# A change to a kernel

A Trainium2 kernel in raw Bass. Each change is traced through the code before it is run; then its result is given, and at the end why.

## The inputs

From the reference program:

~~~python
kernel_name = 'mk_seq_preln_d1_jaxref_r4_9b5737'
~~~

The reference program's inputs, by name, type and shape:

~~~text
L0_attn_x: float32 [8, 1024, 256]
L0_attn_mem: float32 [64, 256]
L0_attn_wq: float32 [256, 256]
L0_attn_wk: float32 [256, 256]
L0_attn_wv: float32 [256, 256]
L0_attn_wo: float32 [256, 256]
L0_attn_w1: float32 [1024, 256]
L0_attn_b1: float32 [1024]
L0_attn_w2: float32 [256, 1024]
L0_attn_b2: float32 [256]
L0_attn_lin1: float32 [256, 256]
L0_attn_lin2: float32 [256, 256]
L0_attn_alpha: float32 []
L0_attn_theta: float32 []
L0_ffn_gate_w: float32 [8, 256]
L0_ffn_gate_b: float32 [8]
L0_ffn_W1: float32 [8, 256, 1024]
L0_ffn_b1: float32 [8, 1024]
L0_ffn_W2: float32 [8, 1024, 256]
L0_ffn_b2: float32 [8, 256]
~~~

## The kernel

This version passes the check below. Parts that the changes do not touch are left out, as marked.

~~~python
import numpy as np
import concourse.bass as bass
from concourse import mybir
from concourse.alu_op_type import AluOpType as ALU
from contextlib import ExitStack
F32 = mybir.dt.float32
F32R = mybir.dt.float32r
BF16 = mybir.dt.bfloat16
I32 = mybir.dt.int32
U16 = mybir.dt.uint16
ACTF = mybir.ActivationFunctionType
AX = mybir.AxisListType
P = 128
B, S, D = 8, 1024, 256
# ... lines 15 to 18 left out
NBLK = NT // P
GRP = 4
NGRP = NBLK // GRP
NPAIR = NBLK // 2
KC = D // P
HC = HID // P
E, TOPK = 8, 2
ROUTED = 4 * 512
CAP = -(-5 * ROUTED * TOPK // (4 * E))
NSLOT = E * CAP
# ... lines 29 to 33 left out
T = GRP * P
SIZES = [GRP] * (NBLK // GRP)
NCH = len(SIZES)
# ... lines 37 to 59 left out
    def at(self, *key):
        n = self.count.get(key if len(key) > 1 else key[0], 0)
        return self.sem, self.base + n * self.step if n else 0
# ... lines 63 to 68 left out
        self.engine, self.seen = engine, {}
    def wait_ge(self, sem, value):
        if value > self.seen.get(sem.num, 0):
            self.engine.wait_ge(sem, value)
            self.seen[sem.num] = value
# ... lines 74 to 157 left out
def attention_phase(nc, io, sems, shared, next_xT, next_b1, oT_out):
    with ExitStack() as ctx:
        made = []
        def sb(name, shape, dt=F32):
            return ctx.enter_context(nc.sbuf_tensor(name, shape, dt))
        def ps(name, shape, dt=F32):
            return ctx.enter_context(nc.psum_tensor(name, shape, dt))
        def signal(name, events, step=1):
            made.append(Signal(sems, name, events, step))
            return made[-1]
# ... lines 168 to 171 left out
        ident, masks = sb("a_ident", [P, P]), sb("a_masks", [P, 3, 2 * P])
# ... lines 173 to 197 left out
        ps_s = ps("ps_scores", [P, 2, 2, 2 * P])
        ps_pt = ps("ps_probT", [P, 2, HEADS, P])
        ps_av = ps("ps_av", [P, KC, 2 * P])
        ps_p = [ps(f"ps_proj{i}", [P, GRP * P]) for i in range(3)]
# ... lines 202 to 204 left out
        use = bank_order()
# ... lines 206 to 258 left out
        def last_bank(c2):
            return ps_av[:, 0] if c2 == 0 else ps_s[:, 1, 0]
# ... lines 261 to 268 left out
        def tensor(e):
            pe = Engine(e)
            def transpose_x(G, h):
# ... lines 272 to 279 left out
                for k in range(KC):
                    for j in range(n):
                        i = e.transpose(ps_x[:, k, j * P:(j + 1) * P], xn[s][:, 2 * h + j, k * P:(k + 1) * P], ident[:])
# ... lines 283 to 316 left out
            def scores(g):
# ... lines 318 to 322 left out
                for c2 in range(2):
                    for n in range(3):
                        for half in range(2):
                            r = slice(half * DH, (half + 1) * DH)
                            i = e.matmul(ps_s[:, half, c2], q_slot(G, n == 0)[r, c2, qc],
                                         (kl if n == 1 else kh)[par][r, c2, kcols], start=n == 0, stop=n == 2)
                i.then_inc(*score_done(g))
            def transpose_p(g):
# ... lines 331 to 333 left out
                for kb in range(2):
                    for h in range(HEADS):
                        i = e.transpose(ps_pt[:, kb, h], p[:, h, kb * P:(kb + 1) * P], ident[:])
# ... lines 337 to 363 left out
            def keep_busy(n):
                pe.wait_ge(*top_made.at(last))
                ones = w["wq"][0]
                for _ in range(n):
                    e.matmul(ps_s[:, 0].rearrange("p a b -> p (a b)"), ones[:, 0, 0:P], ones[:].rearrange("p k d -> p (k d)"),
# ... lines 369 to 498 left out
        def vector(e):
            dve = Engine(e)
            def norm_stats(G, part):
                s, src = G % 2, x_g[G % 2]
# ... lines 503 to 505 left out
                for j in js:
                    i = e.bn_stats(stats[s][:, j], src[:, j])
# ... lines 508 to 513 left out
                if part:
                    dve.wait_ge(*aggr_made.at(G, 1))
                    dve.wait_ge(*rstd_made.at(G - 2))
                    e.tensor_scalar(rstd[s][:, 0], mv[s][:, :, 1], EPS, None, ALU.add).then_inc(*var_made(G))
            def norm_apply(G, part):
                s, src = G % 2, x_g[G % 2]
# ... lines 520 to 522 left out
                for j in range(2 * part, 2 * part + 2):
                    i = e.tensor_scalar(xn[s][:, j], src[:, j], mv[s][:, j, 0:1], rstd[s][:, 1, j:j + 1],
# ... lines 525 to 553 left out
            def maxima(g):
# ... lines 555 to 559 left out
                for h in range(HEADS):
                    i = e.tensor_tensor_reduce(
                        out=p[:, h], in0=ps_s[:, h % 2, h // 2], in1=masks[:, mask], scale=1.0, scalar=-3.0e38,
                        op0=ALU.add, op1=ALU.max, accum_out=sm[:, 0, h:h + 1])
# ... lines 564 to 678 left out
        def sync(e):
# ... lines 680 to 702 left out
            e.dma_start(ident[:], io["ident"]).then_inc(*ident_in(0))
# ... lines 704 to 754 left out
class Routed:
    def __init__(self, sb, sems):
        self.rows = [sb(f"xn2_{i}", [P, GRP, 2 * ROW], U16) for i in range(3)]
        self.slot = [sb(f"scatter_rows{i}", [P, TOPK, GRP], I32) for i in range(2)]
        self.ident = sb("r_ident", [P, P])
        self.w2 = sb("r_w2_h", [P, HC, D], F32R), sb("r_w2_l", [P, HC, D], F32R)
        self.out = [[Signal(sems, f"rows_out{k}{i}", [(C, j) for C in range(i, NCH, 3) for j in range(SIZES[C])], 16, new=True)
                     for i in range(3)] for k in range(TOPK)]
    def tails(self, C):
        return self.rows[C % 3][:, :, 2 * D:].bitcast(F32)
    def landed(self, k, C):
        return self.out[k][C % 3].at(C, SIZES[C] - 1) if C >= 0 else (self.out[k][0].sem, 0)
    def scatter(self, e, io, k, C):
        for j in range(SIZES[C]):
# ... lines 769 to 795 left out
def chunk_blocks(C):
    return slice(sum(SIZES[:C]), sum(SIZES[:C + 1]))
def chunk_pairs(C):
    return [(h, chunk_blocks(C).start // 2 + h) for h in range(SIZES[C] // 2)]
def final_pair(C):
    return SIZES[C] // 2 - 1
def parts_of(C):
    return [slice(0, 2), slice(2, 4)] if C == NCH - 1 else [slice(0, GRP)]
def final_part(C):
    return C, len(parts_of(C)) - 1
# ... lines 806 to 811 left out
def gradient_phase(nc, io, sems, shared, halves, g1, g2, b1n, b2n, first_xT, b1_in, oT_out, chunk_in):
    with ExitStack() as ctx:
        made = []
        def sb(name, shape, dt=F32):
            return ctx.enter_context(nc.sbuf_tensor(name, shape, dt))
        def ps(name, shape, dt=F32):
            return ctx.enter_context(nc.psum_tensor(name, shape, dt))
        def signal(name, events, step=1):
            made.append(Signal(sems, name, events, step))
            return made[-1]
# ... lines 822 to 831 left out
        ident, row_scale, b2c = sb("g_ident", [P, P]), sb("mem_row_scale", [P, P]), sb("b2_col", [P, KC])
# ... lines 833 to 852 left out
        banks = [ps(f"g_bank{i}", [P, 512]) for i in range(8)]
# ... lines 854 to 920 left out
        def tensor(e):
# ... lines 922 to 931 left out
            def transpose_h(p, b):
                g = 2 * p + b
                for half in range(2):
# ... lines 935 to 938 left out
                    for k in range(4):
                        i = e.transpose(acc[:, k * P:(k + 1) * P], hf[g % 2][:, (4 * half + k) * P:(4 * half + k + 1) * P], ident[:])
# ... lines 941 to 954 left out
            def transpose_d(p):
# ... lines 956 to 958 left out
                for b in range(blocks_of(p)):
                    for m in range(KC):
                        i = e.transpose(acc[:, (2 * b + m) * P:(2 * b + m + 1) * P], dpf[:, m, block[b]], ident[:])
# ... lines 962 to 1046 left out
        def scalar(e):
# ... lines 1048 to 1101 left out
            def round_hT(p, b):
                g = 2 * p + b
                for half in range(2):
                    src = bank("hT", g, half)[:].rearrange("p (k t) -> p k t", k=4)
                    act.wait_ge(*hT_done.at(g, half))
                    act.wait_ge(*pred_done.at(p - 1))
                    e.activation(hTh[:, 4 * half:4 * half + 4, block[b]], src, ACTF.Copy).then_inc(*hT_high(g, half))
# ... lines 1109 to 1113 left out
            def round_dp(p):
                n = blocks_of(p)
                src = bank("dT", p)[:, 0:n * D].rearrange("p (b d) -> p b d", b=n)
                act.wait_ge(*dT_done.at(p))
                act.wait_ge(*g2_done.at(p - 1, 3))
                e.activation(dth[:, 0:n], src, ACTF.Copy).then_inc(*dp_high(p))
# ... lines 1120 to 1206 left out
        def vector(e):
# ... lines 1208 to 1219 left out
            def forward(p, b):
                g = 2 * p + b
                t, hfull = sp[g % 4], hf[g % 2]
                for i, hc in enumerate(cols):
# ... lines 1224 to 1233 left out
                    e.scalar_tensor_tensor(rest[g % 2][:, hc], bank("z", g, i)[:], 1.0, hfull[:, hc],
                                           ALU.add, ALU.subtract).then_inc(*rest_made(g, i))
# ... lines 1236 to 1238 left out
            def rest_hT(p, b):
                g = 2 * p + b
                for half in range(2):
                    ks = slice(4 * half, 4 * half + 4)
                    src = bank("hT", g, half)[:].rearrange("p (k t) -> p k t", k=4)
                    dve.wait_ge(*hT_high.at(g, half))
                    e.tensor_tensor(hTl[:, ks, block[b]], src, hTh[:, ks, block[b]], ALU.subtract).then_inc(*hT_low(g, half))
            def residual(p):
                s, N, acc = p % 2, blocks_of(p) * P, bank("pred", p)
                dve.wait_ge(*pred_done.at(p))
                dve.wait_ge(*b2_in.at(0))
                dve.wait_ge(*oT_in[s].at(p))
                dve.wait_ge(*dT_done.at(p - 1))
                dve.wait_ge(*dT_low.at(p - 1))
                for m in range(KC):
                    i = e.scalar_tensor_tensor(
                        dpf[:, m, 0:N], acc[:, m * 2 * P:m * 2 * P + N], b2c[:, m:m + 1], oT_f[s][:, m, 0:N],
                        ALU.add, ALU.subtract, accum_out=db2[:, m, p:p + 1])
                i.then_inc(*dp_made(p))
                if p == NPAIR:
                    dve.wait_ge(*dp_made.at(p))
                    dve.wait_ge(*scale_in.at(0))
                    for m in range(KC):
                        i = e.tensor_tensor(dpf[:, m, 0:N], dpf[:, m, 0:N], row_scale[:], ALU.mult)
                    i.then_inc(*mem_scaled(0))
                    dve.wait_ge(*mem_scaled.at(0))
                    for m in range(KC):
                        i = e.tensor_reduce(db2[:, m, p:p + 1], dpf[:, m, 0:N], AX.X, ALU.add)
                    i.then_inc(*mem_scaled(1))
# ... lines 1268 to 1271 left out
            def rest_dp(p):
                n = blocks_of(p)
                src = bank("dT", p)[:, 0:n * D].rearrange("p (b d) -> p b d", b=n)
                dve.wait_ge(*dp_high.at(p))
                e.tensor_tensor(dtl[:, 0:n], src, dth[:, 0:n], ALU.subtract).then_inc(*dp_low(p))
# ... lines 1277 to 1283 left out
            def add_w2(p, t):
# ... lines 1285 to 1288 left out
                e.tensor_tensor(dst, bank("g2", p, t)[:], dst, ALU.add).then_inc(*g2_added(p, t))
            def add_w1(p, t):
# ... lines 1291 to 1294 left out
                e.tensor_tensor(dst, bank("g1", p, t)[:], dst, ALU.add).then_inc(*g1_added(p, t))
            def fold(n):
# ... lines 1297 to 1300 left out
                e.scalar_tensor_tensor(gt, gt, rates[:, 3:4], old_sb[n], ALU.mult, ALU.add).then_inc(*folded(n))
            def final_w2(t):
# ... lines 1303 to 1305 left out
                e.scalar_tensor_tensor(dst, bank("g2", NPAIR, t)[:], rates[:, 3:4], dst, ALU.mult, ALU.add).then_inc(*g2_added(NPAIR, t))
            def final_w1(t):
# ... lines 1308 to 1310 left out
                e.scalar_tensor_tensor(dst, bank("g1", NPAIR, t)[:], rates[:, 3:4], dst, ALU.mult, ALU.add).then_inc(*g1_added(NPAIR, t))
# ... lines 1312 to 1321 left out
            def scale_biases():
                dve.wait_ge(*mem_scaled.at(1))
                e.tensor_reduce(b2n[:], db2[:], AX.X, ALU.add).then_inc(*b_made(0))
# ... lines 1325 to 1328 left out
                e.scalar_tensor_tensor(b2n[:], b2n[:], rates[:, 3:4], b2c[:], ALU.mult, ALU.add)
# ... lines 1330 to 1340 left out
            residual(0)
# ... lines 1342 to 1346 left out
            for p in range(1, PAIRS):
                g = 2 * p
                if p >= 2:
                    residual(p - 1)
# ... lines 1351 to 1363 left out
                if p == NPAIR:
                    dve.wait_ge(*rates_in.at(0))
                    e.tensor_scalar(rates[:, 2:3], rates[:, 0:1], -1.0, 1.0, ALU.mult, ALU.add).then_inc(*rate_made(0))
# ... lines 1367 to 1383 left out
            residual(NPAIR)
# ... lines 1385 to 1400 left out
            e.scalar_tensor_tensor(b1n[:], bank("sums")[:, 0:HC], rates[:, 3:4], b1c[:], ALU.mult, ALU.add)
# ... lines 1402 to 1405 left out
        def gpsimd(e):
# ... lines 1407 to 1424 left out
            def sum_dz(g):
# ... lines 1426 to 1429 left out
                e.tensor_tensor(dz_sum[:], dz_sum[:], sp[g % 4][:], ALU.add).then_inc(*dz_summed(g))
# ... lines 1431 to 1464 left out
        def sync(e):
# ... lines 1466 to 1484 left out
            e.dma_start(ident[:], io["ident"]).then_inc(*ident_in(0))
# ... lines 1486 to 1522 left out
            e.dma_start(old_sb[2], old[2][1]).then_inc(*old_in[2](0))
            sp_.wait_ge(*xT_low.at(NPAIR))
            load_chunk(e, io, shared, chunk_in, 0)
            sp_.wait_ge(*slope_made.at(TILES - 1))
            e.dma_start(old_sb[3], old[3][1]).then_inc(*old_in[3](0))
            sp_.wait_ge(*seeded.at(TILES - 1, 1))
            load_chunk(e, io, shared, chunk_in, 1)
        with nc.Block() as block_:
            block_.tensor(tensor)
            block_.scalar(scalar)
            block_.vector(vector)
# ... lines 1534 to 1539 stand in the diff
        out += [("gate2", C - 1, m) for m in range(KC) if C]
        out += [("gate1", C, m) for m in range(KC)] + [("om", C, m) for m in range(KC)]
    return out + [("gate2", NCH - 1, m) for m in range(KC)]
def merge_phase(nc, io, sems, shared, routed, halves, g1, g2, b1n, b2n, chunk_in, first_w1, first_w2):
    with ExitStack() as ctx:
        made = []
        def sb(name, shape, dt=F32):
            return ctx.enter_context(nc.sbuf_tensor(name, shape, dt))
        def ps(name, shape, dt=F32):
            return ctx.enter_context(nc.psum_tensor(name, shape, dt))
        def signal(name, events, step=1, new=False):
            made.append(Signal(sems, name, events, step, new))
            return made[-1]
# ... lines 1553 to 1556 left out
        gate, gate_b = sb("gate_w", [P, KC, E]), sb("gate_bias", [P, E])
        ident, before_f = routed.ident, sb("m_before_f", [P, P])
        earlier, ones = sb("m_before", [P, P], BF16), sb("m_ones", [P, P], BF16)
        experts = sb("expert_ids", [P, E])
        neg_half = sb("m_neg_half", [P, GRP])
        counts = sb("expert_counts", [P, TOPK, E])
        xT_f = [t[:].rearrange("p (k t) -> p k t", k=KC) for t in shared.xT]
        oT = [sb(f"m_oT{i}", [P, KC, T]) for i in range(2)]
        x_t = [t[:].rearrange("p (k t) -> p k t", k=KC) for t in shared.x]
        (xTh, oTh), (xTl, oTl) = ([t[:, i * KC * T:(i + 1) * KC * T].rearrange("p (k t) -> p k t", k=KC)
                                   for i in range(2)] for t in halves)
        sig = [sb(f"m_sig{i}", [P, T]) for i in range(NZ)]
        hf = [sb(f"m_hf{i}", [P, T]) for i in range(NZ)]
        hh, hl = sb("m_hh", [P, HC, T], F32R), sb("m_hl", [P, HC, T], F32R)
        om = sb("memT", [P, KC, T])
        omh, oml = (t[:, 2 * KC * D:2 * KC * D + KC * T].rearrange("p (k t) -> p k t", k=KC) for t in shared.keys)
        ga, gb = sb("gate1", [P, KC, T]), sb("gate2", [P, KC, T])
# ... lines 1574 to 1580 stand in the diff
        top, top_p = sb("router_top", [P, GRP, 8]), sb("router_top_p", [P, GRP, TOPK])
        spare = sb("m_spare", [P, 1])
        idx = sb("router_idx", [P, GRP, 8], mybir.dt.uint32)
        idf = sb("router_idf", [P, TOPK, GRP])
        hot = sb("router_hot", [P, GRP + 1, TOPK, E], BF16)
        pos_e, pos = sb("router_pos_e", [P, TOPK, GRP, E]), sb("router_pos", [P, TOPK, GRP])
        keep = sb("router_keep", [P, TOPK, GRP])
        slots, slots2 = sb("router_slot", [P, TOPK, GRP]), sb("router_slot2", [P, TOPK, GRP])
        sidx = routed.slot
# ... lines 1590 to 1598 stand in the diff
        kinds = {k: [u[1:] for u in use if u[0] == k] for k in ("gate1", "gate2", "om")}
        chunks = range(NCH)
        hidden_of = [(C, t) for C in chunks for t in range(HC)]
        own = [range(i, NCH, 2) for i in range(2)]
        n_hot = TOPK * E
        tails = [(C, n) for C in chunks for n in range(len(parts_of(C)))]
        gate_in, gate_b_in, ident_in, before_in, experts_in, tokens_in = (
            signal(f"m_{n}_in", [0], 16) for n in ("gate", "gate_b", "ident", "before", "experts", "tokens"))
        lin_in = [signal(f"lin_in{n}", [0], 16) for n in range(2)]
        oT_in = [signal(f"m_oT_in{i}", [(C, h) for C in own[i] for h, _ in chunk_pairs(C)], 16) for i in range(2)]
# ... lines 1609 to 1615 stand in the diff
        xT_low, oT_low = signal("m_xT_low", chunks[1:]), signal("m_oT_low", chunks)
        lin_low, w2_low = signal("lin_low", range(2)), signal("m_w2_low", range(2))
        om_low = signal("m_om_low", kinds["om"])
        term1 = signal("m_term1", chunks)
        x_added = signal("m_x_added", chunks)
        term2, merged = (signal(f"m_{n}", tails) for n in ("term2", "merged"))
        gate_centred = signal("gate_centred", [0])
        stat_made, aggr_made, var_made, x2_made, numbered = (
            signal(f"m_{n}", tails) for n in ("stat", "aggr", "var", "x2", "numbered"))
        lg_scaled, lg_made, lg_top = (signal(f"m_{n}", chunks) for n in ("lg_scaled", "lg", "lg_top"))
        shifted = signal("m_shifted", [(C, n) for C in chunks for n in range(2)])
        chosen = signal("m_chosen", [(C, n) for C in chunks for n in range(3)])
        weighed = signal("m_weighed", [(C, n) for C in chunks for n in range(3)])
        placed = signal("m_placed", [(C, n) for C in chunks for n in range(8)])
        earlier_made = signal("earlier_made", [0])
        sig_made, h_high = signal("m_sig_made", hidden_of), signal("m_h_high", hidden_of)
        xT_high, oT_high = signal("m_xT_high", chunks[1:]), signal("m_oT_high", chunks)
# ... lines 1633 to 1636 left out
        exp_made = signal("m_exp_made", chunks)
        x1_made, x2_split = (signal(f"m_{n}", tails) for n in ("x1_made", "x2_split"))
        const_set = signal("m_const_set", range(6))
        h_low = signal("m_h_low", [(C, t) for C, t in hidden_of if t < HC - 1])
        rstd_made = signal("m_rstd_made", tails)
# ... lines 1642 to 1656 left out
        def tensor(e):
            pe = Engine(e)
            def hidden(C, t):
                mc, N = slice(t * P, (t + 1) * P), SIZES[C] * P
# ... lines 1661 to 1664 left out
            def gate1(C):
                (wh, wl), N = lin[0], SIZES[C] * P
# ... lines 1667 to 1673 left out
            def gate2(C):
                (wh, wl), N = lin[1], SIZES[C] * P
# ... lines 1676 to 1692 left out
            def memory_out(C, m, half):
                mc, ks, N = slice(m * P, (m + 1) * P), range(4 * half, 4 * half + 4), SIZES[C] * P
# ... lines 1695 to 1699 left out
                i = matmul_split(e, bank("om", C, m)[:, 0:N], [(w2h[:, k, mc], w2l[:, k, mc]) for k in ks],
                                 [(hh[:, k, 0:N], hl[:, k, 0:N]) for k in ks], first=half == 0, last=half == 1)
                if half:
                    i.then_inc(*om_done(C, m))
            def residual(C, n):
                blocks = parts_of(C)[n]
                pe.wait_ge(*merged.at(C, n))
                pe.wait_ge(*ident_in.at(0))
                pe.wait_ge(*x1_made.at(*final_part(C - 1)))
                for j in range(blocks.start, blocks.stop):
# ... lines 1710 to 1715 stand in the diff
                for k in range(KC):
                    i = e.matmul(ps_l[:, 0:E], ones_f[:], gate[:, k], start=k == 0, stop=k == KC - 1)
                i.then_inc(*gate_summed(0))
            def router(C, n):
                blocks = parts_of(C)[n]
                pe.wait_ge(*merged.at(C, n))
                pe.wait_ge(*gate_centred.at(0))
                pe.wait_ge(*lg_scaled.at(C - 1))
                if C == NCH - 1:
                    pe.wait_ge(*placed.at(C - 1, 1))
                for j in range(blocks.start, blocks.stop):
                    for k in range(KC):
                        i = e.matmul(ps_l[:, j * E:(j + 1) * E], ga[:, k, j * P:(j + 1) * P], gate_c[:, k], start=k == 0, stop=k == KC - 1)
                i.then_inc(*logits_done(C, n))
            def dispatch(C):
                pe.wait_ge(*chosen.at(C, 2))
                pe.wait_ge(*earlier_made.at(0))
                pe.wait_ge(*const_set.at(5))
                pe.wait_ge(*lg_scaled.at(C))
                n = SIZES[C]
                out = ps_c[:, 0:(n + 1) * n_hot].rearrange("p (j x) -> p j x", x=n_hot)
                ones_of = hot[:].rearrange("p j k x -> p j (k x)")
                e.matmul(out, earlier[:], ones_of[:, 0:n + 1], start=True, stop=False)
                for i in range(n):
                    x = e.matmul(out[:, i + 1:], ones[:], ones_of[:, i:i + 1].broadcast_to([P, n - i, n_hot]), start=False, stop=i == n - 1)
                x.then_inc(*counts_done(C))
            for C in chunks:
                tail, sent = C >= 1, C >= 2
                hidden(C, 0)
                hidden(C, 1)
                if tail:
                    gate2(C - 1)
# ... lines 1748 to 1755 stand in the diff
                if sent:
                    dispatch(C - 2)
                memory_out(C, 0, 0)
                memory_out(C, 0, 1)
                memory_out(C, 1, 0)
                if C == NCH - 1:
                    dispatch(NCH - 2)
                memory_out(C, 1, 1)
            def keep_busy(n):
                for _ in range(n):
# ... lines 1766 to 1769 left out
            residual(NCH - 1, 0)
            router(NCH - 1, 0)
            residual(NCH - 1, 1)
            router(NCH - 1, 1)
# ... lines 1774 to 1776 left out
        def scalar(e):
            act = Engine(e)
            def hidden(C, t):
                r = (HC * C + t) % NZ
                act.wait_ge(*z_done.at(C, t))
                e.activation(sig[r][:, 0:SIZES[C] * P], ps_z[r][:, 0:SIZES[C] * P], ACTF.Sigmoid, bias=b1n[:, t:t + 1]).then_inc(*sig_made(C, t))
            def round_hidden(C, t):
                act.wait_ge(*h_made.at(C, t))
                act.wait_ge(*om_done.at(C - 1, 1))
                e.activation(hh[:, t, 0:SIZES[C] * P], hf[(HC * C + t) % NZ][:, 0:SIZES[C] * P], ACTF.Copy).then_inc(*h_high(C, t))
            def gate1(C, m):
                act.wait_ge(*merged_T.at(*final_part(C - 1)))
                act.wait_ge(*logits_done.at(*final_part(C - 1)))
                act.wait_ge(*gate1_done.at(C, m))
                e.activation(ga[:, m, 0:SIZES[C] * P], bank("gate1", C, m)[:, 0:SIZES[C] * P], ACTF.Sigmoid).then_inc(*gate1_made(C, m))
            def gate2_part(C, n):
                acc = part_bank(n)[:].rearrange("p (m t) -> p m t", m=KC)
                act.wait_ge(*merged.at(*final_part(C - 1)))
                act.wait_ge(*gate2_done.at(C, n))
                e.activation(gb[:, :, columns(parts_of(C)[n])], acc, ACTF.Sigmoid).then_inc(*gate2_made(C, n))
            def gate2(C):
                act.wait_ge(*merged.at(*final_part(C - 1)))
                for m in range(KC):
                    act.wait_ge(*gate2_done.at(C, m))
                    e.activation(gb[:, m, 0:SIZES[C] * P], bank("gate2", C, m)[:, 0:SIZES[C] * P], ACTF.Sigmoid).then_inc(*gate2_made(C, m))
            def memory_out(C, m):
                N, acc = SIZES[C] * P, bank("om", C, m)
                act.wait_ge(*om_done.at(C, m))
                if C < NCH - 1:
                    act.wait_ge(*term2.at(*final_part(C - 1)))
# ... lines 1807 to 1810 left out
            def round_xT(C):
                act.wait_ge(*chunk_in[C % 2].at(C, final_pair(C)))
                act.wait_ge(*z_done.at(C - 1, HC - 1))
                e.activation(xTh[:, :, 0:SIZES[C] * P], xT_f[C % 2][:, :, 0:SIZES[C] * P], ACTF.Copy).then_inc(*xT_high(C))
            def round_oT(C):
                act.wait_ge(*oT_in[C % 2].at(C, final_pair(C)))
                act.wait_ge(*gate1_done.at(C - 1, 1))
                e.activation(oTh[:, :, 0:SIZES[C] * P], oT[C % 2][:, :, 0:SIZES[C] * P], ACTF.Copy).then_inc(*oT_high(C))
            def round_lin(n):
                act.wait_ge(*lin_in[n].at(0))
                e.activation(lin[n][0][:], lin_f[n][:], ACTF.Copy).then_inc(*lin_high(n))
            def round_w2(k):
                r = slice(4 * k, 4 * k + 4)
                e.activation(w2h[:, r], g2[:, r], ACTF.Copy).then_inc(*w2_high(k))
            def copy_x1(C, n):
                s, blocks = C % 2, parts_of(C)[n]
                act.wait_ge(*merged_T.at(C, n))
                act.wait_ge(*x1_out[s].at(C - 2))
                if C < NCH - 1:
# ... lines 1830 to 1836 stand in the diff
                for k in range(TOPK):
                    act.wait_ge(*routed.landed(k, C - 3))
                e.activation(rows[C % 3][:, blocks, 0:2 * D].rearrange("p j (s n) -> p j s n", s=2),
                             x2[:, blocks].bitcast(U16).rearrange("p j (n s) -> p j s n", s=2), ACTF.Copy).then_inc(*x2_split(C, n))
            def exponent(C):
                act.wait_ge(*shifted.at(C, 1))
                act.wait_ge(*weighed.at(C - 1, 2))
                e.activation(pr[:, 0:SIZES[C]], below[:, 0:SIZES[C]], ACTF.Exp).then_inc(*exp_made(C))
            def load_sigmoid():
                act.wait_ge(*const_set.at(1))
                e.activation(spare[:], neg_half[:, 0:1], ACTF.Sigmoid)
            for C in chunks:
# ... lines 1849 to 1904 left out
        def vector(e):
            dve = Engine(e)
            def hidden(C, t):
# ... lines 1908 to 1910 left out
                N = SIZES[C] * P
                e.scalar_tensor_tensor(hf[r][:, 0:N], ps_z[r][:, 0:N], b1n[:, t:t + 1], sig[r][:, 0:N], ALU.add, ALU.mult).then_inc(*h_made(C, t))
            def rest_hidden(C, t):
                dve.wait_ge(*h_high.at(C, t))
                N = SIZES[C] * P
                e.tensor_tensor(hl[:, t, 0:N], hf[(HC * C + t) % NZ][:, 0:N], hh[:, t, 0:N], ALU.subtract).then_inc(*h_low_last(C))
            def first_term(C):
                dve.wait_ge(*gate1_made.at(C, 1))
                e.tensor_tensor(ga[:], ga[:], oT[C % 2][:], ALU.mult).then_inc(*term1(C))
            def add_x(C):
                dve.wait_ge(*term1.at(C))
                dve.wait_ge(*x_in[C % 2].at(C))
                e.tensor_tensor(ga[:], ga[:], x_t[C % 2][:], ALU.add).then_inc(*x_added(C))
            def second_term(C, n):
# ... lines 1925 to 1930 left out
                for m in range(KC):
                    i = e.scalar_tensor_tensor(gb[:, m, cols], bank("om", C, m)[:, cols], b2n[:, m:m + 1], gb[:, m, cols], ALU.add, ALU.mult)
                i.then_inc(*term2(C, n))
            def merge(C, n):
# ... lines 1935 to 1937 left out
                e.tensor_tensor(ga[:, :, cols], ga[:, :, cols], gb[:, :, cols], ALU.add).then_inc(*merged(C, n))
            def rest_om(C, m):
                N = SIZES[C] * P
# ... lines 1941 to 1943 left out
                else:
                    e.scalar_tensor_tensor(oml[:, m, 0:N], bank("om", C, m)[:, 0:N], b2n[:, m:m + 1], omh[:, m, 0:N],
                                           ALU.add, ALU.subtract).then_inc(*om_low(C, m))
            def rest_xT(C):
                dve.wait_ge(*xT_high.at(C))
                N = SIZES[C] * P
                e.tensor_tensor(xTl[:, :, 0:N], xT_f[C % 2][:, :, 0:N], xTh[:, :, 0:N], ALU.subtract).then_inc(*xT_low(C))
            def rest_oT(C):
                dve.wait_ge(*oT_high.at(C))
                N = SIZES[C] * P
# ... lines 1954 to 1961 left out
            def centre_gate():
                dve.wait_ge(*gate_summed.at(0))
                for k in range(KC):
                    i = e.scalar_tensor_tensor(gate_c[:, k], ps_l[:, 0:E], -1.0 / D, gate[:, k], ALU.mult, ALU.add)
                i.then_inc(*gate_centred(0))
            def sums(C):
                return x1[C % 2] if C < NCH - 1 else ps_r
            def norm_stats(C, n):
                y, blocks = sums(C), parts_of(C)[n]
                js = range(blocks.start, blocks.stop)
                dve.wait_ge(*(x1_made if C < NCH - 1 else merged_T).at(C, n))
                dve.wait_ge(*aggr_made.at(*final_part(C - 1)))
# ... lines 1974 to 1977 left out
                dve.wait_ge(*x2_made.at(*final_part(C - 1)))
# ... lines 1979 to 1982 left out
                dve.wait_ge(*rstd_made.at(*final_part(C - 1)))
                e.tensor_scalar(rstd[:, 0, blocks], mv[:, blocks, 1], EPS, None, ALU.add).then_inc(*var_made(C, n))
            def norm_apply(C, n):
                y, blocks = sums(C), parts_of(C)[n]
                dve.wait_ge(*rstd_made.at(C, n))
                dve.wait_ge(*x2_split.at(*final_part(C - 1)))
                for j in range(blocks.start, blocks.stop):
                    i = e.tensor_scalar(x2[:, j], y[:, j], mv[:, j, 0:1], rstd[:, 1, j:j + 1], ALU.subtract, ALU.mult)
                i.then_inc(*x2_made(C, n))
                for k in range(TOPK):
                    dve.wait_ge(*routed.landed(k, C - 3))
                dve.wait_ge(*tokens_in.at(0))
                dve.wait_ge(*const_set.at(3))
                e.tensor_copy(routed.tails(C)[:, blocks, 0], tokens[:, C * GRP + blocks.start:C * GRP + blocks.stop]).then_inc(*numbered(C, n))
# ... lines 1997 to 2006 stand in the diff
                e.tensor_tensor(lg[:, 0:n], lg[:, 0:n], gate_b[:].unsqueeze(1).broadcast_to(wide), ALU.add).then_inc(*lg_made(C))
                dve.wait_ge(*lg_made.at(C))
                dve.wait_ge(*shifted.at(C - 1, 1))
                for j in range(n):
                    i = e.max(top[:, j], lg[:, j])
                i.then_inc(*lg_top(C))
            def shift(C):
                n, best = SIZES[C], top[:, 0:SIZES[C], 0:1]
                dve.wait_ge(*lg_top.at(C))
                dve.wait_ge(*exp_made.at(C - 1))
                e.tensor_tensor(below[:, 0:n, 0:E], lg[:, 0:n], best.broadcast_to([P, n, E]), ALU.subtract).then_inc(*shifted(C, 0))
                e.tensor_tensor(below[:, 0:n, E:], top[:, 0:n, 0:TOPK], best.broadcast_to([P, n, TOPK]), ALU.subtract).then_inc(*shifted(C, 1))
            def weigh(C):
                n = SIZES[C]
                dve.wait_ge(*exp_made.at(C))
                e.tensor_reduce(sm[:, 0, 0:n], pr[:, 0:n, 0:E], AX.X, ALU.add).then_inc(*weighed(C, 0))
# ... lines 2023 to 2025 left out
                dve.wait_ge(*placed.at(C - 1, 7))
                e.tensor_tensor(top_p[:, 0:n], pr[:, 0:n, E:], sm[:, 1, 0:n].unsqueeze(2).broadcast_to([P, n, TOPK]),
                                ALU.mult).then_inc(*weighed(C, 2))
            def choose_experts(C):
                n, wide = SIZES[C], [P, SIZES[C], E]
                dve.wait_ge(*lg_top.at(C))
                for j in range(n):
                    i = e.max_index(idx[:, j], top[:, j], lg[:, j])
                i.then_inc(*chosen(C, 0))
                dve.wait_ge(*chosen.at(C, 0))
                dve.wait_ge(*placed.at(C - 1, 5))
                e.tensor_copy(idf[:, :, 0:n], idx[:, 0:n, 0:TOPK].rearrange("p j k -> p k j")).then_inc(*chosen(C, 1))
                dve.wait_ge(*chosen.at(C, 1))
                dve.wait_ge(*experts_in.at(0))
                dve.wait_ge(*counts_done.at(C - 1))
                dve.wait_ge(*placed.at(C - 1, 2))
# ... lines 2042 to 2044 left out
                i.then_inc(*chosen(C, 2))
            def dispatch(C):
                n, wide = SIZES[C], [P, SIZES[C], E]
                dve.wait_ge(*counts_done.at(C))
                dve.wait_ge(*const_set.at(2))
                dve.wait_ge(*placed.at(C - 1, 7))
                for k in range(TOPK):
                    src = ps_c[:, 0:n * n_hot].rearrange("p (j k x) -> p j k x", k=TOPK, x=E)[:, :, k]
                    i = e.tensor_tensor(pos_e[:, k, 0:n], src, counts[:, k].unsqueeze(1).broadcast_to(wide), ALU.add)
                i.then_inc(*placed(C, 0))
                dve.wait_ge(*placed.at(C, 0))
                e.tensor_tensor(counts[:], counts[:], ps_c[:, n * n_hot:(n + 1) * n_hot].rearrange("p (k x) -> p k x", x=E),
                                ALU.add).then_inc(*placed(C, 1))
                e.tensor_tensor(pos_e[:, :, 0:n], pos_e[:, :, 0:n], hot[:, 0:n].rearrange("p j k x -> p k j x"), ALU.mult).then_inc(*placed(C, 2))
                dve.wait_ge(*placed.at(C, 2))
                e.tensor_reduce(pos[:, :, 0:n], pos_e[:, :, 0:n], AX.X, ALU.add).then_inc(*placed(C, 3))
                dve.wait_ge(*placed.at(C, 3))
                e.tensor_scalar(keep[:, :, 0:n], pos[:, :, 0:n], float(CAP), None, ALU.is_lt).then_inc(*placed(C, 4))
                e.scalar_tensor_tensor(slots[:, :, 0:n], idf[:, :, 0:n], float(CAP), pos[:, :, 0:n], ALU.mult, ALU.add).then_inc(*placed(C, 5))
                dve.wait_ge(*placed.at(C, 4))
                e.tensor_scalar(slots2[:, :, 0:n], keep[:, :, 0:n], -OUTSIDE, OUTSIDE, ALU.mult, ALU.add).then_inc(*placed(C, 6))
                dve.wait_ge(*placed.at(C, 6))
                for k in range(TOPK):
                    dve.wait_ge(*routed.landed(k, C - 2))
                e.tensor_tensor(sidx[C % 2][:, :, 0:n], slots[:, :, 0:n], slots2[:, :, 0:n], ALU.add)
                dve.wait_ge(*const_set.at(3))
                dve.wait_ge(*weighed.at(C, 2))
                e.tensor_tensor(routed.tails(C)[:, 0:n, 1:1 + TOPK], top_p[:, 0:n],
                                keep[:, :, 0:n].rearrange("p k j -> p j k"), ALU.mult).then_inc(*placed(C, 7))
            for C in chunks:
# ... lines 2075 to 2093 left out
                hidden(C, 6)
                hidden(C, 7)
                if C == 0:
                    rest_w2(1)
                if sent:
                    choose_experts(C - 2)
                rest_hidden(C, 7)
                if C == 0:
                    rest_lin(1)
                    dve.wait_ge(*before_in.at(0))
                    e.tensor_copy(earlier[:], before_f[:]).then_inc(*earlier_made(0))
                    centre_gate()
                if tail:
                    norm_stats(C - 1, 0)
                if sent:
                    dispatch(C - 2)
                if tail:
                    router(C - 1)
                    shift(C - 1)
                if C == NCH - 1:
                    choose_experts(C - 1)
                if tail:
                    norm_apply(C - 1, 0)
                if C + 1 < NCH:
                    rest_xT(C + 1)
                rest_om(C, 0)
# ... lines 2120 to 2135 left out
            router(NCH - 1)
# ... lines 2137 to 2143 left out
        def gpsimd(e):
            pool = Engine(e)
            def rest_hidden(C, t):
                pool.wait_ge(*h_high.at(C, t))
                N = SIZES[C] * P
# ... lines 2149 to 2154 left out
            def scatter(C, k):
                pool.wait_ge(*placed.at(C, 7))
                pool.wait_ge(*numbered.at(*final_part(C)))
                pool.wait_ge(*x2_split.at(*final_part(C)))
# ... lines 2159 to 2162 left out
            for C in range(3):
                i = e.memset(routed.tails(C), 0.0)
            i.then_inc(*const_set(3))
            e.memset(ones_f[:], 1.0).then_inc(*const_set(4))
            e.memset(hot[:, GRP], 0.0).then_inc(*const_set(5))
            for C in chunks:
# ... lines 2169 to 2179 left out
        def sync(e):
            sp = Engine(e)
            def load_oT(C):
                sp.wait_ge(*merged.at(*final_part(C - 2)))
                for h, pair in chunk_pairs(C):
                    e.dma_start(oT[C % 2][:, :, 2 * h * P:(2 * h + 2) * P], io["oT_d"][pair]).then_inc(*oT_in[C % 2](C, h))
            def load_x(C):
                sp.wait_ge(*x_added.at(C - 2))
                e.dma_start(x_t[C % 2], io["xT"][C]).then_inc(*x_in[C % 2](C))
            def store_x1(C):
                sp.wait_ge(*x1_made.at(*final_part(C)))
                e.dma_start(x1_v[:, chunk_blocks(C)], x1[C % 2][:, 0:SIZES[C]]).then_inc(*x1_out[C % 2](C))
# ... lines 2192 to 2197 stand in the diff
            e.dma_start(experts[:], io["experts"]).then_inc(*experts_in(0))
            e.dma_start(tokens[:], io["tokens"]).then_inc(*tokens_in(0))
            for n, k in enumerate(("lin1", "lin2")):
                e.dma_start(lin_f[n][:], io[k + "T"].rearrange("(c p) n -> p c n", p=P)).then_inc(*lin_in[n](0))
            for C in chunks:
                if C + 1 < NCH:
                    load_oT(C + 1)
                if C >= 1:
                    store_x1(C - 1)
                if C + 1 < NCH:
# ... lines 2208 to 2225 left out
ROUNDS = TOPK * E
def expert_phase(nc, io, sems, shared, routed, s1, s2, w1_in, w2_in):
    with ExitStack() as ctx:
        made = []
        def sb(name, shape, dt=F32):
            return ctx.enter_context(nc.sbuf_tensor(name, shape, dt))
        def ps(name, shape, dt=F32):
            return ctx.enter_context(nc.psum_tensor(name, shape, dt))
        def signal(name, events, step=1, new=False):
            made.append(Signal(sems, name, events, step, new))
            return made[-1]
        ident, b1 = routed.ident, sb("e_b1", [P, E, HC])
        b2 = sb("e_b2", [P, E, D])
# ... lines 2239 to 2253 left out
        ps_z = [ps(f"e_ps_z{i}", [P, 2, 512]) for i in range(2)]
        ps_x = ps("e_ps_x", [P, 4 * D])
        ps_y = [ps(f"e_ps_y{i}", [P, 512]) for i in range(2)]
# ... lines 2257 to 2290 left out
        def first_view(n):
            bs = groups[0][n]
            src = first_bank(n)[:, 0:KC * len(bs) * P].rearrange("p (a m t) -> p m a t", m=KC, t=P)
            return slice(bs[0], bs[-1] + 1), src
        def turn(i, b):
            return ps_y[(SB * i + b) % 2][:, 0:D]
        def tensor(e):
            pe = Engine(e)
            def transpose_first(n):
                bs, out = groups[0][n], first_bank(n)
                for a, b in enumerate(bs):
                    pe.wait_ge(*(act_joined.at(b) if b in by_act else dve_joined.at(b)))
                    for m in range(KC):
                        x = e.transpose(out[:, (a * KC + m) * P:(a * KC + m + 1) * P], first_rows[:, b, m * P:(m + 1) * P], ident[:])
# ... lines 2305 to 2342 left out
        def scalar(e):
# ... lines 2344 to 2369 left out
            def round_first(n):
                bs, src = first_view(n)
                act.wait_ge(*first_T.at(n))
                e.activation(xh[:].rearrange("p m (b t) -> p m b t", t=P)[:, :, bs], src, ACTF.Copy).then_inc(*xT_high(0, n))
            def up(i, t):
# ... lines 2375 to 2377 left out
                e.activation(hf[(HC * i + t) % NHF][:].rearrange("p (s n) -> p s n", s=2), ps_z[t % 2][:, :, 0:HALF],
                             ACTF.Relu, bias=b1[:, i % E, t:t + 1]).then_inc(*h_full(i, t))
# ... lines 2380 to 2394 left out
        def vector(e):
# ... lines 2396 to 2405 left out
            def slot_tokens(i):
# ... lines 2407 to 2412 left out
                e.scalar_tensor_tensor(token[i % 2][:], x[:, :, 0], -1.0, empty[:], ALU.add, ALU.add).then_inc(*token_made(i))
                dve.wait_ge(*y_made.at(i - 2, SB - 1))
                e.tensor_copy(prob[i % 2][:], x[:, :, 1 + i // E]).then_inc(*prob_made(i))
# ... lines 2416 to 2423 left out
            def rest_first(n):
                bs, src = first_view(n)
                dve.wait_ge(*xT_high.at(0, n))
                e.tensor_tensor(xl[:].rearrange("p m (b t) -> p m b t", t=P)[:, :, bs], src,
# ... lines 2428 to 2435 left out
            def add_bias(i, b):
# ... lines 2437 to 2439 left out
                e.scalar_tensor_tensor(rows[:, b], b2[:, i % E], prob[i % 2][:, b:b + 1], rows[:, b],
                                       ALU.mult, ALU.add).then_inc(*rows_made(i, b))
            def weigh(i, b):
# ... lines 2443 to 2445 left out
                e.scalar_tensor_tensor(ys[:, b], turn(i, b), prob[i % 2][:, b:b + 1], rows[:, b], ALU.mult, ALU.add).then_inc(*y_made(i, b))
# ... lines 2447 to 2499 left out
        def sync(e):
            sp = Engine(e)
            def load_slots(i):
# ... lines 2503 to 2510 left out
                for C in range(NCH - 3, NCH):
                    sp.wait_ge(*routed.landed(i // E, C))
                x = x_v[i // E][i % E]
# ... lines 2514 to 2519 left out
            def load_w1(i):
# ... lines 2521 to 2523 left out
                e.dma_start(s1[:], io["W1"][i % E].rearrange("(c p) n -> p c n", p=P)).then_inc(*w1_in(i))
            def load_w2(i):
                sp.wait_ge(*w2_low.at(i - 1, 1))
                e.dma_start(s2[:], io["W2"][i % E].rearrange("(c p) n -> p c n", p=P)).then_inc(*w2_in(i))
# ... lines 2528 to 2547 left out
def build(nc, io):
# ... lines 2549 to 2552 left out
    with ExitStack() as ctx:
        def sb(name, shape, dt=F32):
            return ctx.enter_context(nc.sbuf_tensor(name, shape, dt))
# ... lines 2556 to 2559 left out
        w1_in, w2_in = Signal(sems, "e_w1_in", range(TOPK * E), 16), Signal(sems, "e_w2_in", range(TOPK * E), 16)
# ... lines 2561 to 2578 left out
def layouts(a):
    t = np.ascontiguousarray
    io = {"x": a["L0_attn_x"].reshape(NT, D), "memp": np.zeros((P, D), np.float32)}
# ... lines 2582 to 2591 left out
    io["gate_b"] = t(np.broadcast_to(a["L0_ffn_gate_b"], (P, E)))
    io["W1"], io["W2"] = a["L0_ffn_W1"], a["L0_ffn_W2"]
    io["eb1"] = t(a["L0_ffn_b1"].reshape(E, HC, P).transpose(2, 0, 1))
    io["eb2"] = t(np.broadcast_to(a["L0_ffn_b2"], (P, E, D)))
    io["ident"] = np.eye(P, dtype=np.float32)
# ... lines 2597 to 2599 left out
    io["experts"] = t(np.broadcast_to(np.arange(E, dtype=np.float32), (P, E)))
# ... lines 2601 to 2608 left out
    io = {k: nc.dram_tensor("in_" + k, v.shape, F32, kind="ExternalInput").ap() for k, v in arrays.items()}
# ... lines 2610 to 2613 left out
~~~

## The check

Each version is built for the chip and then run in the instruction-level simulator with its race detector on. The run must end, and the outputs must be finite and agree with the reference within bounds. A version can fail by a data race, a semaphore race, a deadlock, NaN or inf, wrong values, a read of memory that it has not written, or a refusal by the build. The simulator fills memory that was never written with NaN and refuses most reads of bytes that still belong to an earlier tile.

## Change 1, to the kernel above

~~~diff
--- before.py
+++ after.py
@@ -1534,6 +1534,7 @@
             block_.gpsimd(gpsimd)
             block_.sync(sync)
         sems.give_back(made)
+UNIT = 171
 def merge_banks():
     out = []
     for C in range(NCH):
@@ -1574,7 +1575,8 @@
         x1 = [sb("x1_0", [P, GRP, D]), shared.oT[:].rearrange("p (j d) -> p j d", j=GRP)]
         rows = routed.rows
         x2 = sb("xn2_full", [P, GRP, D])
-        gate_c, ones_f = sb("gate_centred", [P, KC, E]), sb("m_ones_f", [P, P])
+        turned = sb("ident_and_gate", [P, KC, P + E])
+        gate_c, ones_f = turned[:, :, P:], sb("m_ones_f", [P, P])
         stats, mv, rstd = sb("m_stats", [P, GRP, 6]), sb("m_mv", [P, GRP, 2]), sb("m_rstd", [P, 2, GRP])
         lg, below, pr = sb("logits", [P, GRP, E]), sb("logits_below", [P, GRP, E + TOPK]), sb("router_probs", [P, GRP, E + TOPK])
         sm = sb("router_sum", [P, 2, GRP])
@@ -1590,9 +1592,10 @@
         tokens = sb("token_numbers", [P, NBLK])
         ps_z = [ps(f"m_ps_z{i}", [P, T]) for i in range(NZ)]
         ps_o = [ps(f"m_ps_o{i}", [P, T]) for i in range(2)]
-        ps_r = ps("m_ps_r", [P, GRP, D])
-        ps_s = ps("m_ps_s", [P, 512])
-        ps_l, ps_c = ps_s[:, 0:GRP * E], ps_s[:, GRP * E:]
+        ps_t = ps("m_ps_t", [P, 3 * 512])
+        units = ps_t[:, 0:GRP * KC * UNIT].rearrange("p (j k x) -> p j k x", k=KC, x=UNIT)
+        ps_r = ps_t[:, 0:GRP * D].rearrange("p (j d) -> p j d", j=GRP)
+        ps_l, ps_c = ps_t[:, GRP * KC * UNIT:GRP * KC * UNIT + GRP * E], ps_t[:, GRP * KC * UNIT + GRP * E:]
         x1_v = io["out"].rearrange("(b p) d -> p b d", p=P)
         use = merge_banks()
         turn = {u: n for n, u in enumerate(use)}
@@ -1609,7 +1612,10 @@
         x_in, x1_out = ([signal(f"m_{n}{i}", own[i], 16) for i in range(2)] for n in ("x_in", "x1_out"))
         z_done = signal("m_z_done", hidden_of)
         gate1_done, gate2_done, om_done = (signal(f"m_{k}_done", kinds[k]) for k in ("gate1", "gate2", "om"))
-        merged_T, logits_done = (signal(n, tails) for n in ("merged_T", "logits_done"))
+        merged_T = signal("merged_T", tails)
+        logits_done = signal("logits_done", [u for u in tails if u[0] == NCH - 1])
+        turned_in = signal("m_turned_in", range(KC), 16)
+        lg_summed = signal("m_lg_summed", chunks[:-1])
         gate_summed = signal("gate_summed", [0])
         counts_done = signal("counts_done", chunks)
         h_made, h_low_last = signal("m_h_made", hidden_of), signal("m_h_low_last", chunks)
@@ -1710,6 +1716,18 @@
                     for m in range(KC):
                         i = e.transpose(ps_r[:, j, m * P:(m + 1) * P], ga[:, m, j * P:(j + 1) * P], ident[:])
                 i.then_inc(*merged_T(C, n))
+            def residual_router(C):
+                pe.wait_ge(*merged.at(C, 0))
+                for k in range(KC):
+                    pe.wait_ge(*turned_in.at(k))
+                pe.wait_ge(*gate_centred.at(0))
+                pe.wait_ge(*x1_made.at(*final_part(C - 1)))
+                if C:
+                    pe.wait_ge(*lg_summed.at(C - 1))
+                for j in range(SIZES[C]):
+                    for k in range(KC):
+                        i = e.matmul(units[:, j, k, 0:P + E], ga[:, k, j * P:(j + 1) * P], turned[:, k], start=True, stop=True)
+                i.then_inc(*merged_T(C, 0))
             def sum_gate():
                 pe.wait_ge(*gate_in.at(0))
                 pe.wait_ge(*const_set.at(4))
@@ -1748,8 +1766,7 @@
                 for t in range(2, HC):
                     hidden(C, t)
                 if tail:
-                    residual(C - 1, 0)
-                    router(C - 1, 0)
+                    residual_router(C - 1)
                 gate1(C)
                 if C == 0:
                     sum_gate()
@@ -1830,7 +1847,11 @@
                     act.wait_ge(*x2_made.at(*final_part(C - 2)))
                 else:
                     act.wait_ge(*x2_made.at(C, n))
-                e.activation(x1[s][:, blocks], ps_r[:, blocks], ACTF.Copy).then_inc(*x1_made(C, n))
+                if C < NCH - 1:
+                    e.activation(x1[s][:].rearrange("p j (k d) -> p (j k) d", k=KC),
+                                 units[:, :, :, 0:P].rearrange("p j k d -> p (j k) d"), ACTF.Copy).then_inc(*x1_made(C, n))
+                else:
+                    e.activation(x1[s][:, blocks], ps_r[:, blocks], ACTF.Copy).then_inc(*x1_made(C, n))
             def split_x2(C, n):
                 blocks = parts_of(C)[n]
                 act.wait_ge(*x2_made.at(C, n))
@@ -1997,10 +2018,14 @@
             def router(C):
                 n, wide = SIZES[C], [P, SIZES[C], E]
                 src = ps_l.rearrange("p (j x) -> p j x", x=E)
-                dve.wait_ge(*logits_done.at(*final_part(C)))
+                dve.wait_ge(*(merged_T.at(C, 0) if C < NCH - 1 else logits_done.at(*final_part(C))))
                 dve.wait_ge(*gate_b_in.at(0))
                 dve.wait_ge(*chosen.at(C - 1, 0))
                 dve.wait_ge(*shifted.at(C - 1, 0))
+                if C < NCH - 1:
+                    src = lg[:]
+                    e.tensor_reduce(lg[:], units[:, :, :, P:P + E].rearrange("p j k x -> p j x k"), AX.X, ALU.add).then_inc(*lg_summed(C))
+                    dve.wait_ge(*lg_summed.at(C))
                 dve.wait_ge(*rstd_made.at(*final_part(C)))
                 e.tensor_tensor(lg[:, 0:n], src[:, 0:n], rstd[:, 1, 0:n].unsqueeze(2).broadcast_to(wide), ALU.mult).then_inc(*lg_scaled(C))
                 dve.wait_ge(*lg_scaled.at(C))
@@ -2192,6 +2217,8 @@
             load_oT(0)
             load_x(0)
             e.dma_start(gate[:], io["gateT"].rearrange("(c p) n -> p c n", p=P)).then_inc(*gate_in(0))
+            for k in range(KC):
+                e.dma_start(turned[:, k, 0:P], io["ident"]).then_inc(*turned_in(k))
             e.dma_start(gate_b[:], io["gate_b"]).then_inc(*gate_b_in(0))
             e.dma_start(ident[:], io["ident"]).then_inc(*ident_in(0))
             e.dma_start(before_f[:], io["before"]).then_inc(*before_in(0))
~~~

### Trace

1. The diff, in order:
   - `UNIT = 171` is added.
   - SBUF `turned` is `[P, KC, P + E]`, and `gate_c` becomes its last 8 columns.
   - PSUM `ps_r` and `ps_s` merge into `ps_t` of 1536 fp32, viewed as `units`, `ps_r`, `ps_l` and `ps_c`.
   - `logits_done` keeps only the last chunk's events; `turned_in` (two events, step 16) and `lg_summed` are new.
   - PE gains `residual_router(C)`, which replaces `residual` and `router` for every chunk but the last.
   - ACT `copy_x1` reads `units[..., 0:P]`.
   - DVE `router` reduces `units[..., P:P+E]` into `lg`.
   - SP issues two identity DMAs into `turned`.

2. Do the units cross a bank? They start at 0, 171, 342, 513, 684, 855, 1026 and 1197, each 136 wide. Unit 2 ends at 478, unit 5 at 991 and unit 7 at 1333. None crosses 512 or 1024. `ps_l` is 1368..1399 and `ps_c` is 1400..1535, 136 columns for the 80 that `dispatch` uses. The tensor is three banks, the same as 2 + 1 before. Bank 2 now holds units 6 and 7 as well as `ps_l` and `ps_c`.

3. Are the values right? Each unit is `ga` block transposed times `[I | gate_c]`, with `start=True, stop=True`. Columns 0..127 give the transposed block, and columns 128..135 give that k's share of the logits. DVE reduces over k after the rearrange to `p j x k`, shape [128, 4, 8] into `lg`. Then `src = lg[:]` is multiplied by rstd after `dve.wait_ge(*lg_summed.at(C))`. The `x1` view `p (j k) d` takes eight runs of 128 in the original order. The arithmetic agrees.

4. Do `start=True` matmuls in bank 2 damage a count group? The Trainium skill's PSUM page says that bits, not data, are cleared, and that matmuls complete in program order. `dispatch` finishes its whole group before another start on PE, so no sum is lost.

5. Is the missing `logits_done` for early chunks safe? `at` returns value 0 for an absent key, so ACT `gate1` keeps only `merged_T.at(*final_part(C - 1))`. The last matmul of `residual_router` now signals that, and it covers all reads of `ga`. DVE `router` waits on `merged_T` too. Closed.

6. `units` reuse, chunk 0 to chunk 1: PE waits `x1_made` (ACT copy) and `lg_summed.at(0)` (DVE reduce). DVE `dispatch` reads `ps_c` in bank 2 before `router(C-1)` in DVE order, with its `placed(C, 1)` increment following a wait on `placed(C, 0)`. DVE `dispatch(C-2)` therefore reads before `lg_summed(C-1)`, and `residual_router(C)` comes later still. The last chunk's `residual` overwrites banks 0 and 1. PE `dispatch(NCH-2)` has already waited `lg_scaled.at(NCH-2)`, which follows the reduce.

7. ACT against DVE in bank 2: `norm_stats(C-1, 0)` waits `x1_made.at(C-1, 0)` and stands before DVE `dispatch(C-2)` and `router(C-1)`. The two readers are ordered.

8. ACT against PE in bank 2. In loop trip C=2, PE issues `residual_router(1)`, `gate1(2)`, `dispatch(0)`. ACT `copy_x1(1, 0)` reads units 6 and 7 after `merged_T`. `dispatch(0)` waits on `chosen.at(0, 2)`, `earlier_made`, `const_set` and `lg_scaled.at(0)`. None of these follows `x1_made(1)`, because DVE runs `choose_experts(0)` before `norm_stats(1, 0)`. Before the change these were different banks. The waits inside `gate1` and the ACT order are left out, so an indirect order cannot be excluded. This is a serious possible conflict, with gate1's matmuls between the two in time.

9. Who writes `turned` before its first read? DVE `centre_gate` writes the gate columns and signals `gate_centred`. The identity columns come from
   `e.dma_start(turned[:, k, 0:P], io["ident"]).then_inc(*turned_in(k))` for k = 0 and 1, back to back. No wait stands between them. Both increments go to one semaphore, with base b: full values b+16 and b+32.

10. The reader runs `for k in range(KC): pe.wait_ge(*turned_in.at(k))`. The first trip waits b+16; `seen` holds less, so the wait is emitted. The second waits b+32. Can different increments meet the first wait? Two DMAs are in flight, each adding up to 16 in parts. The skill's DMA page says that two in-flight DMAs sharing a semaphore let the second one's engine completions fill the count of the first, and that completion is not FIFO per issuing engine. So b+16 can be met by a mixture, unless PE already knows both loads complete.

11. Does the second wait repair the data? At b+32 both transfers have landed, and the first matmul follows it. The bytes are safe. The intermediate wait would remain ambiguous, though, if nothing orders PE after both loads, and it is an emitted instruction of its own.

12. Does the surrounding code take such partial waits? `oT_in` has two DMAs per chunk and is waited only at `final_pair`. `routed.landed` waits for the last scatter of its group. `lin_in` gives each of its two back-to-back loads its own signal. Those are full-count or single-transfer waits. No printed line waits at a middle value with two loads outstanding, so none supports the new one.

13. Could another dependency order the two increments before PE reaches the wait? SP issues the DMAs with no completion wait between them. `gate_centred` is waited after `turned_in`, so it comes too late to order them before that wait. Being late in time does not order the increment with the wait.

14. Deadlock: PE in trip C waits `lg_summed(C-2)`, which DVE gives in trip C-1 after PE's `dispatch(C-3)`. In trip 1, `residual_router(0)` waits only for the identity loads, `gate_centred` from trip 0 and `merged(0, 0)`. No cycle appears. Growth of SBUF is 1 KiB per partition (1088 bytes in place of 64), and the total cannot be formed.

15. Weighing: the values and the cross-bank layout hold. The wait at b+16 in trip 1 is met before the possible bank 2 conflict of trip 2, and its ambiguity looks likely. The bank conflict hangs on unprinted lines. The forecast is a semaphore race on `m_turned_in`, with a PSUM bank conflict between `dispatch` and `copy_x1` as second candidate.

Verdict before the run: it fails with a semaphore race (chance of passing: 24 in 100).

### Result

The version failed with a data race.

~~~text
PsumBankConflict: PSUM bank conflict (core 0): PE WRITE(m_ps_t) and the earlier Activation READ(m_ps_t) both use PSUM bank 7, partitions 0-31, and nothing orders them: the earlier instruction is Activation instruction #1504 and engine PE is only synchronized with Activation instructions through #1500.
Prior Instruction I-21832 : ACT Activation wait:S[qk_done_26]>=200 out=[dt.float32@shared_oT_set:[[1024, 128], [1, 1024]]] in=[dt.float32@m_ps_t_set:[[1536, 128], [171, 8], [1, 128]], 0, 1, 0] func=ActivationFunctionType.Copy  update:S[h_low_v_68]++1
Current Instruction I-19376 :  PE Matmult wait:S[qk_high_49]>=79 out=[dt.float32@m_ps_t_set+1400:[[1536, 128], [1, 80]]] in=[dt.bfloat16@router_hot_set:[[80, 128], [1, 80]], dt.bfloat16@m_before_set:[[128, 128], [1, 128]]] start_tensor_calc=True stop_tensor_calc=False tile_size=(128, 128) tile_position=(0, 0) 
~~~

## Trying a fix

Step 8: Activation #1504, reading eight `[171, 8]` unit runs, is `copy_x1`; the PE write at `m_ps_t_set+1400` is `dispatch`. PE must wait for `x1_made` of chunk C - 1, directly before `dispatch(C - 2)`. Step 10's `turned_in` wait is changed too, to the full count.

~~~diff
--- before.py
+++ after.py
@@ -1719,6 +1719,5 @@
             def residual_router(C):
                 pe.wait_ge(*merged.at(C, 0))
-                for k in range(KC):
-                    pe.wait_ge(*turned_in.at(k))
+                pe.wait_ge(*turned_in.at(KC - 1))
                 pe.wait_ge(*gate_centred.at(0))
                 pe.wait_ge(*x1_made.at(*final_part(C - 1)))
@@ -1772,4 +1771,5 @@
                     sum_gate()
                 if sent:
+                    pe.wait_ge(*x1_made.at(C - 1, 0))
                     dispatch(C - 2)
                 memory_out(C, 0, 0)
~~~

The new wait puts every read of units 6 and 7 before the count matmuls; `dispatch(NCH - 2)` inherits it. One wait at 32 above the base counts both identity loads. The risk is a deadlock if ACT needs `om_done` of the same trip before `copy_x1`, but the message shows the copy ahead of `dispatch`, so that is unlikely. Other printed users of bank 2 are ordered. Left-out lines and the numerical bounds remain the smaller risks. Chance of passing: 85 in 100.

The patched version passed the check.

The run confirms that the `x1_made` wait closes the conflict without deadlock, though the patched version was not run on a chip. It cures the fault and gives up overlap between `copy_x1(C - 1, 0)` and `dispatch(C - 2)`, and with it that of the PE matmuls queued behind `dispatch`. "Every read of units 6 and 7" is too wide: the wait orders ACT's read before the count matmuls. DVE's reduce in `router(C - 1)` reads those units after them, since DVE `dispatch(C - 2)` stands before it and waits for `counts_done.at(C - 2)`. "PE must wait ... directly before" is too strict: any place between `residual_router(C - 1)` and `dispatch(C - 2)` in that trip orders the pair. Ahead of `gate1(C)` it could deadlock if ACT issues its `gate1(C, m)` before the copy, and the ACT order is left out. The `turned_in` hunk was not tested alone, so its need is unproven.

## Why change 1 failed

The deciding rule is the Trainium skill's, from its PSUM page: two engines in one bank and quadrant at once raise a collision, even at disjoint columns. Before the change, `ps_r` and `ps_s` were separate tensors in separate banks, so `dispatch` needed no wait for the copy. By that page, an overlap in time on a chip would raise the error and could give the copy wrong data.

The trace in hindsight. Step 15 went wrong. Step 8 had found the true pair and the missing wait, but step 15 ranked it below the `turned_in` wait as hanging on unprinted lines. The printed waits of `dispatch` stop at `lg_scaled.at(C)`, and none that step 8 lists follows `x1_made` of the next chunk.

Steps 9 to 13 led to a forecast of failure at `pe.wait_ge(*turned_in.at(k))`. Step 11 limits what was at stake: the wait at b+32 precedes the first matmul, so no byte is consumed on the weaker value. The failing run reached an odd chunk's copy, in trip 2 or later and so past these waits of trip 1, and reported nothing about them. The patched version waits for the full count alone, which is a clearer form, but its pass does not show that the earlier form would fail. Step 12's finding that no printed line has such a middle wait was no evidence that the check rejects one.

The order that step 6 gives for DVE's count reads holds, and the patch leaves it in place. The 1088 against 64 bytes of step 14 also recounts.

To carry over. When a change packs formerly separate PSUM tensors into one bank, list every reader and writer of that bank on each engine and check that any two accesses by different engines to the same bank and quadrant are ordered, in one direction or the other, reads against reads and disjoint columns included.
